# A change to a kernel

A Trainium2 kernel in raw Bass. Each change is traced through the code before it is run; then its result is given, and at the end why.

## The inputs

From the reference program:

~~~python
kernel_name = 'mk_xattn_ffn_d1_seqx_r4_8ee709'
~~~

The reference program's inputs, by name, type and shape:

~~~text
x: float32 [1, 2048, 256]
ctx_1024: float32 [1, 1601, 256]
mask_BxS2_ik0: int32 [1, 1601]
L0_xattn_Wq: float32 [256, 256]
L0_xattn_Wk: float32 [256, 256]
L0_xattn_Wv: float32 [256, 256]
L0_xattn_Wo: float32 [256, 256]
L0_xattn_Wg: float32 [256, 256]
L0_xattn_bg: float32 [256]
L0_ffn_gate_w: float32 [256, 8]
L0_ffn_w1: float32 [8, 256, 128]
L0_ffn_w2: float32 [8, 128, 256]
L0_ffn_w3: float32 [8, 256, 128]
~~~

## The kernel

This version passes the check below. Parts that the changes do not touch are left out, as marked.

~~~python
from contextlib import ExitStack
import numpy as np
import concourse.bass as bass
from concourse import mybir
F32 = mybir.dt.float32
BF16 = mybir.dt.bfloat16
F32R = mybir.dt.float32r
I32 = mybir.dt.int32
U32 = mybir.dt.uint32
ALU = mybir.AluOpType
ACT = mybir.ActivationFunctionType
AX_X = mybir.AxisListType.X
P = 128
TOK, KEYS, D, H, DK = 2048, 1601, 256, 16, 16
E, HID = 8, 128
CH = 512
NC = TOK // CH
TPC = CH // P
NT = TOK // P
KT = (KEYS + P - 1) // P
KD = D // P
KP = 1602
G = H // 4
O_BANK = 7
ORDER = (1, 2, 3, 0)
POS = {c: p for p, c in enumerate(ORDER)}
NSLOT = 2
MASKED = -(2.0 ** 99)
FLOOR = -1.0e20
TINY = 1.0e-30
PASS = 1 / 2.4
READ_ACT, READ_DVE, SIGNAL, DRAIN = 50, 65, 30, 170
RELOAD, SWITCH, HOP, LOAD, PIECE = 107, 0, 2500, 9000, 3000
SPREAD = 0.6
TURN = {"values": 150, "scores": 270, "other": 200}
PAIRED = ("st", "mx",)
IDLE_PRODUCTS = 16
AHEAD = 1000
TOLERANCE = 100
MOST = {"st": 3, "mx": 5}
PATIENCE = {"turn": 1000, "route": 3000, "project": 6000, "weights": 0, "blocks": 4000, "adds": 30000}
EPS = 1e-5
VW = DK + 1
KEYS_LAST = G * (NC - 2)
SETS = ((1,2,3),(0,))
RING = 3
SET_OF = {c: s for s, chunks in enumerate(SETS) for c in chunks}
ROOM = tuple(TPC * len(chunks) for chunks in SETS)
COUNT = tuple(2 * TPC * len(chunks) + E - 1 for chunks in SETS)
PAIRS = [(s, b, min(2, count - b)) for s, count in enumerate(COUNT) for b in range(0, count, 2)]
LAST_PAIR = tuple(sum(-(-count // 2) for count in COUNT[:s + 1]) - 1 for s in range(len(SETS)))
NAMED = 4
WIDE = 2 * TPC + 2
WIDE_NUMBERS = 9
ROW = D + 1
BASE = 2 * P * len(PAIRS)
FILL = 8
FILLS = [(s, r, min(r + FILL, E * ROOM[s] + E - 1)) for s in range(len(SETS)) for r in range(0, E * ROOM[s] + E - 1, FILL)]
FILL_FROM, FILL_EVERY = 62000, 7500
XIN, YOUT, GOT, RING = 3, 8, 4, 2
LAGS = {"bx": 0, "bab": 1, "bh": 2, "by": 3, "bp": 4}
MOVED = LAST_PAIR[-2] + 1
HELD, MATCHES, HELD_Y = 6, 3, YOUT // 2
W_STEP = 3 * D
Q_PARTS = (0, 0, 1)
HALF = P // 2
K_PARTS = (0, 1, 0)
HP = H // 2
GP = 2
ROW_MASK = len(Q_PARTS) * DK
ROW_MAX = HALF - 2
ROWS = HALF
KEYS_OF = ((0, 1), (2,), (3,), ())
FIRST_M = (1, 0, 0, 0)
FIRST_TILE = (0, 8, 12, KT, KT)
ARRIVE = {"x": 5500, "wk": 6800, "wq": 8000, "wv": 12000, "wg": 18000, "ctx": (6800, 8500, 20000, 22000)}
def key_tiles(c):
    return min(TPC * (c + 1), KT)
def key_rows(j):
    return min(P, KEYS - P * j)
def chunk_keys(c):
    return min(CH, KEYS - CH * c)
def unit_width(n, j):
    return CH - max(0, P * (j - TPC * ORDER[n // G]))
def max_pieces(n):
    c, out = ORDER[n // G], []
    for qt in range(TPC):
# ... lines 88 to 90 left out
        if seen > CH:
            pieces = -(-(seen - CH) // CH)
            width = -(-(seen - CH) // (2 * pieces)) * 2
            spans += [(min(CH + width * k, seen - width), width) for k in range(pieces)]
        for slot, (k0, w) in enumerate(spans):
            for h in range(4):
                out.append((qt, h, k0, w, i < KT and k0 + w == seen, slot))
    return out
def freed_by(ex):
    return KEYS_LAST + (4 * W_STEP * (ex + 1) - 1) // (4 * (KP - CH)) // 2
def mate(e):
    return (*e[:-1], e[-1] + 1)
def shares(n, j):
    off, width = CH - unit_width(n, j), unit_width(n, j)
    return [(off, off + width // 2), (off + width // 2, CH)] if j and width > CH // 2 else [(off, CH)]
def early(e):
    return POS[e[3]] == 0 if e[1] == "q" else e[3] in KEYS_OF[0]
def fast(e):
    return early(e) and e[2] == 0
def on_dve(e):
    return e[0] == "norm" and (POS[e[2]] >= 2 if e[1] else POS[e[2]] == 0)
# ... lines 112 to 126 left out
def router(c):
    return [("gT", c, 0), ("gT", c, 1), ("wo", c, 0), ("wo", c, 1), ("bn", 1, c), ("stat", 1, c),
            ("norm", 1, c), ("xT1", c, 0), ("xT1", c, 1), ("logits", c), ("rexp", c), ("rank0", c), ("rank1", c),
            ("rank", c), ("cnt", c), ("wide", c), ("scat", c)] + ([("table", SET_OF[c])] if c == SETS[SET_OF[c]][-1] else [])
def wide_on_dve(c):
    return POS[c] >= 2
def block_steps():
    steps, count = [], len(PAIRS)
    for i in range(count + max(LAGS.values())):
        for kind, lag in LAGS.items():
            if (MOVED if kind == "bp" else 0) <= i - lag < count:
                steps.append((kind, i - lag))
    return steps
def halves():
    return [(c, part) for c in ORDER for part in range(2)]
def kept(c):
    return SET_OF[c] == len(SETS) - 1
def consumer(e):
    kind = e[0]
# ... lines 146 to 151 left out
    if kind in ("v", "xT0", "st", "mT", "by"):
        return "act"
    if kind in ("gT", "xT1"):
        return "act"
    return "dve" if kind in ("gate", "mx", "oT", "wo", "logits", "cnt", "bx", "bab", "bh") else None
def pe_time(e):
    kind = e[0]
# ... lines 159 to 164 left out
    if kind in LAGS:
        return PAIRS[e[1]][2] * {"bx": 260, "bab": 720, "bh": 130, "by": 370, "bp": 960}[kind]
    if kind == "pv":
        q0, q1 = shares(e[2], e[3])[e[4]]
        return 4 * PASS * (q1 - q0) + 60
    return {"sel": 230, "v": 860, "gate": 1720, "wo": 1720, "xT0": 450, "xT1": 450, "gT": 450, "oT": 450, "mT": 230,
            "logits": 900, "cnt": 500}.get(kind, 0)
def read_time(e):
    kind, per = e[0], (1 / 1.2, READ_ACT) if consumer(e) == "act" else (1 / 0.96, READ_DVE)
# ... lines 174 to 181 left out
    if kind in ("v", "logits"):
# ... lines 183 to 186 left out
ALONE = {"bn": ("dve", 750), "stat": ("dve", 1350), "mred": ("dve", 170),
         "rank0": ("dve", 900), "rank1": ("dve", 1200), "rank": ("dve", 1800), "sigmoid": ("act", 3500),
         "ocopy": ("act", 480), "rexp": ("act", 200), "table": ("dve", 3500), "add": ("dve", 1300)}
THEN = {"stat": 1050, "mred": 1100, "mT": 2300, "ws": 2700, "gm": 750, "norm": 4900, "scat": 10400, "bsc": 2520, "wide": 9800}
ADD_POOL = 2300
def make_plan():
    units = [(n, j) for n in range(NC * G) for j in range(key_tiles(ORDER[n // G]))]
    last_unit = {n: u for u, (n, _) in enumerate(units)}
    pieces = {n: len(max_pieces(n)) for n in range(NC * G)}
    scores = [[("st", u, n, j, h) for h in range(4)] for u, (n, j) in enumerate(units)]
    values = []
    for u, (n, j) in enumerate(units):
        values.extend(("pv", u, n, j, part) for part in range(len(shares(n, j))))
        if u == last_unit[n]:
            values.append(("ocopy", n))
    maxima = [[("mx", n, k) for k in range(pieces[n])] for n in range(NC * G)]
    streams = {
# ... lines 204 to 211 left out
        "weights": [[("ws", ex)] for ex in range(E)],
        "loads": [[("bl", i)] for i in range(len(PAIRS))],
        "blocks": [[e] for e in block_steps()],
        "returns": [[("bsc", i)] for i in range(MOVED)],
        "fills": [[("fill", i)] for i in range(len(FILLS))],
        "backs": [[("back", *o)] for o in halves() if not kept(o[0])],
        "adds": [[(kind, *o)] for o in halves() for kind in ("add", "out")],
    }
    total = sum(pe_time(("mx", n, k)) for n in range(NC * G) for k in range(pieces[n]))
    share = [sum(pe_time(("mx", n, k)) for n in range(G * p, G * (p + 1)) for k in range(pieces[n])) / total for p in range(NC)]
    due, before = {}, 0.0
    for p in range(2, NC):
        steps = projections(p)
        before += share[p - 2]
        for i, e in enumerate(steps):
            due[e] = before + share[p - 1] * SPREAD * i / len(steps)
    plan, places, done, others = [], {}, {}, {"pool": [], "sp": []}
    lane, last, column, seen, mode = [0.0, 0.0], 0.0, False, 0.0, "other"
    free = {"act": 0.0, "dve": 0.0, "pool": 0.0}
    bank_free, bank_user = [0.0] * 8, [None] * 8
    loaded, norm, stage_free, kq_count, kq_index = 0.0, None, [0.0, 0.0], 0, {}
    def all_st(n):
        return [("st", last_unit[n], n, key_tiles(ORDER[n // G]) - 1, h) for h in range(4)]
    def needs(e):
        kind = e[0]
        if kind in ("bn", "stat", "norm"):
# ... lines 238 to 267 left out
        if kind == "st":
            return [("mT", e[2]), ("v", e[3])] + ([("pv", e[1] - 2, *units[e[1] - 2], len(shares(*units[e[1] - 2])) - 1)] if e[1] >= 2 else [])
        if kind == "pv":
            out = [("st", e[1], e[2], e[3], h) for h in range(4)]
            return out + ([("ocopy", e[2] - 1)] if e[3] == 0 and e[2] else [])
        if kind == "ocopy":
            u = last_unit[e[1]]
            return [("pv", u, *units[u], len(shares(*units[u])) - 1)] + ([("oT", e[1] - 1)] if e[1] else [])
        if kind == "oT":
            return [("ocopy", e[1])] + ([("gT", ORDER[e[1] // G - 1], 1)] if e[1] % G == 0 and e[1] else [])
# ... lines 278 to 286 left out
            return [("norm", 1, e[1])]
        if kind in ("logits", "rexp", "rank0", "rank1", "rank", "cnt", "wide", "scat"):
            order = ("xT1", "logits", "rexp", "rank0", "rank1", "rank", "cnt", "wide", "scat")
            was = order[order.index(kind) - 1]
            fills = [("fill", i) for i, (s, _, _) in enumerate(FILLS) if s == SET_OF[e[1]]] if kind == "scat" else []
            return [(was, e[1], 1) if was == "xT1" else (was, e[1])] + fills
        if kind == "prologue_end":
            return [("gate", ORDER[-1], 1), ("kq", "q", 1, ORDER[-1]), ("v", KT - 1)]
        if kind == "ws":
            return [("prologue_end",)] + all_st(freed_by(e[1]))
        if kind == "fill":
            return [("xT0", ORDER[0], 1)]
        if kind == "table":
            return [("cnt", SETS[e[1]][-1])]
        if kind == "bl":
            s = PAIRS[e[1]][0]
            return ([("table", s)] + [("scat", c) for c in SETS[s]] + all_st(G * (NC - 1) - 1)
                    + ([("bx", e[1] - XIN)] if e[1] >= XIN else []))
        if kind == "bx":
            return [("bl", e[1])] + ([("bab", e[1] - 2)] if e[1] >= 2 else [])
        if kind == "bab":
            return [("bx", e[1]), ("ws", E - 1)]
        if kind == "bh":
            return [("bab", e[1])]
        if kind == "by":
            if e[1] >= MOVED + HELD_Y:
                return [("bh", e[1]), ("bp", e[1] - HELD_Y)]
            if e[1] >= MOVED:
                slots = (2 * (e[1] - MOVED), 2 * (e[1] - MOVED) + 1)
                return [("bh", e[1])] + [("bsc", i) for i in range(MOVED) if i % YOUT in slots]
            return [("bh", e[1])] + all_st(NC * G - 1) + ([("bsc", e[1] - YOUT)] if e[1] >= YOUT else [])
        if kind == "bp":
            return [("by", e[1]), ("oT", NC * G - 1), ("scat", ORDER[-1])]
        if kind == "bsc":
            return [("by", e[1])]
        if kind == "back":
            return [("bl", len(PAIRS) - 1)] + ([("bsc", i) for i, (s, _, _) in enumerate(PAIRS) if s == SET_OF[e[1]]] + [("pv", len(units) - 1, *units[-1], len(shares(*units[-1])) - 1)] +
                    [("add", *o) for o in halves()[:max(0, halves().index(e[1:]) - GOT + 1)]])
        if kind == "add":
            return [("bp", len(PAIRS) - 1)] if kept(e[1]) else [("back", *e[1:])]
        if kind == "out":
            return [("add", *e[1:])]
        return []
    def arrival(e):
        kind = e[0]
        if kind == "bn" and not e[1]:
            return ARRIVE["x"] if POS[e[2]] == 0 else 20000
        if kind == "kq":
            return ARRIVE["ctx"][e[3]] if e[1] == "k" else ARRIVE["wq"]
        if kind == "fill":
            return FILL_FROM + FILL_EVERY * e[1]
        return {"v": ARRIVE["wv"], "gate": ARRIVE["wg"]}.get(kind, 0)
    def start(e):
        if e[0] in ("bn",) and norm not in (None, e[1:]):
            return None
        if any(d not in done for d in needs(e)):
            return None
        at = max([done[d] for d in needs(e)], default=0.0)
        at = max(at, arrival(e))
        if e in due and seen < due[e] and e not in done:
            return None
        if not pe_time(e):
            return at
        if e[0] == "kq":
            at = max(at, stage_free[kq_count % 2] - pe_time(e))
        if e[0] in ("st", "mx"):
            at = max(at, lane[half(e)], last + 4)
        else:
            at = max(at, *lane)
        if e[0] in PAIRED:
            at = max(at, *lane)
        if consumer(e):
            at = max(at, sorted(bank_free[b] for b in banks(e))[1 if e[0] in PAIRED else 0] + SIGNAL)
# ... lines 360 to 366 left out
            two = e[0] in PAIRED
            if len(held) >= most - two:
                at = max(at, held[most - 1 - two] + SIGNAL)
        if mode != mode_of(e):
            at += SWITCH
        return at
    def banks(e):
        return range(HELD if ("bp", MOVED) in done else 7)
    def serve(engine, at, cost):
        free[engine] = max(free[engine], at) + cost
        return free[engine]
    def on_pool(e, at):
        begin = max(free["pool"], at)
        others["pool"].append((begin, len(plan), e))
        return serve("pool", at, THEN[e[0]])
    def on_sp(e, at):
        others["sp"].append((at, len(plan), e))
    def alone(e, at):
        nonlocal loaded
        kind = e[0]
        if kind == "add" and not kept(e[1]):
            begin = max(free["pool"], at)
            others["pool"].append((begin, len(plan), e))
            return serve("pool", at, ADD_POOL) + 60
        if kind in ALONE:
            at = serve(ALONE[kind][0], at, ALONE[kind][1]) + 60
        if kind == "norm" and on_dve(e):
            return serve("dve", at, 1500) + 60
        if kind == "wide" and wide_on_dve(e[1]):
            return serve("dve", at, 3200) + 60
        if kind in THEN:
            at = on_pool(e, at) + (HOP if kind in ("scat", "bsc") else 60)
        elif kind in ("kload", "qload"):
            on_sp(e, at)
            loaded = max(loaded, at) + LOAD
            at = loaded + HOP
        elif kind in ("bl", "back", "fill"):
            on_sp(e, at)
            at += PIECE + 2500 * (kind == "back")
        elif kind in ("prologue_end", "out"):
            on_sp(e, at)
            at += 10000
        return at
    def put(e, at):
        nonlocal last, column, norm, seen, kq_count, mode
        plan.append(e)
        kind = e[0]
        if kind == "bn":
            norm = e[1:]
        elif kind in ("xT0", "xT1") and e[2] == 1:
            norm = None
        if kind == "mx":
            seen += pe_time(e) / total
        if not pe_time(e):
            done[e] = alone(e, at)
            return
        idle = at > max(last, *lane) + 1
        turned = mode_of(e) != mode
        mode = mode_of(e)
        end = at + pe_time(e) + (TURN[mode] if turned else RELOAD if idle else 0)
        if kind in ("st", "mx"):
            end += 100 if kind == "st" and e[3] >= TPC * ORDER[e[2] // G] else 166 if kind == "mx" and max_pieces(e[1])[e[2]][4] else 0
            lane[half(e)] = end
        else:
            lane[0] = lane[1] = end
        last, column = at, kind == "pv"
        done[e] = end + DRAIN
        engine = consumer(e)
        if e == ("bp", MOVED):
            places[e] = (HELD, bank_user[HELD])
        if engine:
            b = min(banks(e), key=lambda i: (bank_free[i], i))
            places[e] = (b, bank_user[b])
            at = done[e] + SIGNAL
            if kind == "kq":
                ring = kq_count % 2
                kq_index[e[1:]] = ring
                kq_count += 1
                at = serve("act", max(at, stage_free[ring]), 480) + 60
                if early(e):
                    at = serve("dve", at, 600)
                    over = at
                else:
                    at = serve("act", at, 480)
                    begin = max(free["pool"], at)
                    others["pool"].append((begin, len(plan), e))
                    over = serve("pool", at, 1300)
                if not fast(e):
                    on_sp(e, over)
# ... lines 456 to 460 left out
            if kind == "bab":
                wide = PAIRS[e[1]][2] * HID
                at = serve("act", at, wide / 1.2 + 80) + 200
                at = serve("dve", at, 2 * (wide / 0.96 + 120))
            elif kind in ("bx", "bh") or kind == "by" and engine == "dve":
                wide = PAIRS[e[1]][2] * (P if kind == "bh" else D)
                at = serve("act", at, wide / 1.2 + 80) + 200
                at = serve("dve", at, wide / 0.96 + 90)
                if kind == "bh" and e[1] >= MOVED:
                    serve("dve", at, PAIRS[e[1]][2] * 600)
            else:
                at = serve(engine, at, read_time(e))
            bank_free[b], bank_user[b] = at + 100, e
            done[e] = bank_free[b]
# ... lines 475 to 478 left out
    def deadline(name, e, at):
        if name == "maxima" and e[1] >= G * (NC - 1):
            return first_at[e] + 5000
        if name in ("scores", "maxima") and consumer(e) and e[0] != "mT":
            return free[consumer(e)] - pe_time(e) - DRAIN - (AHEAD if name == "scores" else 0)
        if name == "values" and e[0] == "pv":
            more = sum(len(g) for g in streams["scores"] if g[0][1] <= e[1] + 1) if "scores" in streams else 0
            return free["act"] + more * 476 - pe_time(e) - 400
        if name == "project" and loads_made < 4:
            return first_at[e] + 500
# ... lines 489 to 493 left out
    while any(streams.values()):
# ... lines 495 to 509 left out
        _, name, e, at = best
# ... lines 511 to 518 left out
        for one in both:
            put(one, at)
    return plan, units, places, {k: [e for _, _, e in sorted(v)] for k, v in others.items()}
def mode_of(e):
    return {"pv": "values", "st": "scores", "mx": "scores"}.get(e[0], "other")
def half(e):
    return (e[4] if e[0] == "st" else max_pieces(e[1])[e[2]][1]) % 2 if e[0] in ("st", "mx") else 0
def build(nc, x, ctx_t, mask, wq_t, wk_t, wv_t, wo_t, wg_t, bg, gate_w, w1, w2, w3, out):
    plan, units, places, others = make_plan()
    item_at = {}
    for engine in ("act", "dve"):
        item_at.update({e: i for i, e in enumerate([e for e in plan if consumer(e) == engine])})
    kq_at = {e: i for i, e in enumerate([e for e in plan if e[0] == "kq"])}
    kq_list = list(kq_at)
    norm_at = {e[1:]: i for i, e in enumerate([e for e in plan if e[0] == "norm"])}
    last_unit = {n: u for u, (n, _) in enumerate(units)}
    last_st = {e[1]: e for e in plan if e[0] == "st"}
    first_mx = {e[1]: e for e in reversed(plan) if e[0] == "mx"}
    unit_first = {e[1]: e for e in reversed(plan) if e[0] == "st"}
    first_of = {e[2]: e for e in reversed(plan) if e[0] == "st"}
    first_st = next(e for e in plan if e[0] == "st")
    last_sel = [e for e in plan if e[0] == "sel"][-1]
    first_sel = next(e for e in plan if e[0] == "sel")
    last_mx = {e[1]: e for e in plan if e[0] == "mx"}
    early = [e for e in plan if e[0] in ("kq", "v", "xT0", "gate", "sel")]
    early_of = {engine: [e for e in early if consumer(e) == engine][-1] for engine in ("act", "dve")}
    sel_of = {engine: [e for e in plan if e[0] == "sel" and consumer(e) == engine][-1] for engine in ("act", "dve")}
    got_at = {o: i for i, o in enumerate(halves())}
    with ExitStack() as ctx:
        def sb(name, shape, dt, stack=ctx):
            return stack.enter_context(nc.sbuf_tensor(name, shape, dt))
        def sem(name):
            return ctx.enter_context(nc.semaphore(name))
        def scratch(name, shape, dt):
            return nc.dram_tensor(name, shape, dt, kind="Internal").ap()
        k_parts = scratch("k_parts", (2, D, KEYS), F32)
        q_parts = scratch("q_parts", (2, D, TOK), F32)
        sent = [scratch(f"sent{s}", (E * ROOM[s] + E - 1, P, ROW), F32) for s in range(len(SETS))]
        fed = scratch("fed", (BASE + 2 * TOK, D), F32)
        x_sb = sb("x_sb", [P, NT, D], F32)
        gate_sb = sb("gate_sb", [P, NC, TPC * D], F32)
# ... lines 560 to 574 left out
        with ExitStack() as results:
            y_sb = sb("y_sb", [P, YOUT, 2, D], F32, results)
        y_held = sb("y_held", [P, HELD_Y, 2, 2, D], F32R)
        probs = sb("probs", [P, NSLOT, 4, CH], F32)
# ... lines 579 to 655 left out
        which = sb("which", [P, 32], F32)
# ... lines 657 to 668 left out
        idle = probs[:, 1, 0, :]
        got = words[:, 0:GOT * 4 * D].rearrange("p (g k t d) -> p g k t d", g=GOT, k=2, t=2)
        to_i = r_two[:, :, :, :].rearrange("p k t e -> p (k t e)")[:, 0:2 * len(PAIRS)].bitcast(I32)
        row_in = gate_sb[:, ORDER[0]:ORDER[0] + 2, :].rearrange("p c w -> p (c w)")[:, 0:XIN * 2 * ROW].rearrange("p (i k d) -> p i k d", i=XIN, k=2)
# ... lines 673 to 678 left out
        psum = {i: ctx.enter_context(nc.psum_tensor(f"bank{i}", [P, CH], F32)) for i in range(8)}
        def y_part(i, low):
            return y_held[:, (i - MOVED) % HELD_Y, low, 0:PAIRS[i][2], :]
        def y_parts_free(engine, i):
            j = i - MOVED
            if j >= HELD_Y:
                engine.wait_ge(moved, j - HELD_Y + 1)
            else:
                for r in (2 * j, 2 * j + 1):
                    engine.wait_ge(y_stored[r], 16 * sum(PAIRS[o][2] for o in range(r, MOVED, YOUT)))
        def matches_to(i):
            return 1 + sum(PAIRS[o][2] for o in range(MOVED, i + 1))
        def kept_at(t):
            return psum[O_BANK if t < 2 else HELD][:, D * (t % 2):D * (t % 2 + 1)]
        def bank_of(e):
            return psum[places[e][0]]
        def keys_at(b, rows, hp, k0, w):
            side = kaug0[b:b + rows, hp, k0:k0 + w] if k0 < CH else kaug1[b:b + rows, hp, k0 - CH:k0 - CH + w]
            return side
        def made(e):
            return (act_full if consumer(e) == "act" else dve_full), item_at[e] + 1
        def taken(e):
            return (act_read if consumer(e) == "act" else dve_read), item_at[e] + 1
# ... lines 702 to 727 left out
        gate_ready = sem("gate_ready")
        pv_done = sem("pv_done")
        mx_reduced = sem("mx_reduced")
        nm_ready = sem("nm_ready")
# ... lines 732 to 755 left out
        h_hi_ready = sem("h_hi_ready")
        y_stored = [sem(f"y_stored{i}") for i in range(YOUT)]
        got_landed = [sem(f"got_landed{i}") for i in range(GOT)]
        added = sem("added")
        half_added = sem("half_added")
        kept_added = sem("kept_added")
        place_row_ready = sem("place_row_ready")
        matched = sem("matched")
        y_hi_ready = sem("y_hi_ready")
# ... lines 765 to 768 left out
        def xn_user(i):
            second, c = next(k for k, at in norm_at.items() if at == i)
            return ("xT1" if second else "xT0", c, 1)
        def sel_dst(e):
            _, what, c, pair = e
            if what == "q":
                return qaug[0][:, pair, :]
            return kaug0[:, pair, :] if c == 0 else kaug1[:, pair, CH * (c - 1):CH * c]
        def rows_of(c):
            return other_row if POS[c] == NC - 1 else row_sb
        def att_of(c):
            return other_att if POS[c] == NC - 1 else att_all
        def att_cols(c, a, tile):
            t = tile // P
            return att_of(c)[:, 2 * a + t // 2, P * (t % 2):P * (t % 2 + 1)]
        def att_half(c, half):
            return att_of(c)[:, :, 0:D].rearrange("p (a h) (t q) -> p h t a q", h=2, t=2)[:, half]
        def compared(c):
            return (att_of(c)[:, a, 0:TPC * E * E].rearrange("p (t i j) -> p t i j", t=TPC, i=E) for a in (0, 1))
        def normed(second, c):
            return rows_of(c) if second else xn_sb
        def named(table, s, b, engine, most):
            count = min(NAMED, COUNT[s] - b)
            _, values = nc.values_load_multi_w_load_instructions(table[0:1, s, b:b + count], engines=[engine], min_val=0, max_val=most,
                                                                 skip_runtime_bounds_check_because="the table's values are bounded by its last step")
            return {(s, b + k): value for k, value in enumerate(values)}
        def landed(i):
            return row_landed[i % XIN], 16 * sum(PAIRS[o][2] for o in range(i % XIN, i + 1, XIN))
        def wide(c, k, t):
            return (rows_of(c) if k else att_of(c))[:, t, :]
        def widen(engine, c):
            engine.wait_ge(*made(("xT1", c, 1)))
            engine.wait_ge(numbers, WIDE_NUMBERS)
            for k in range(2):
                engine.tensor_scalar((rows_of(c) if k else att_of(c))[:, :, D], to_f[:, 0:TPC], 1.0 if kept(c) else float(BASE + TOK * k + CH * c), None, ALU.add).then_inc(rows_wide, 1)
            for t in range(TPC):
                for k in range(2):
                    engine.tensor_scalar(wide(c, k, t)[:, 0:D], rows_of(c)[:, t, 0:D], wanted[:, k, t:t + 1], None, ALU.mult).then_inc(rows_wide, 1)
        def lower_part(engine, e):
            i, (_, what, m, c) = kq_at[e], e
            w = min(CH, KEYS - CH * c) if what == "k" else CH
            parts = stage[i % 2]
            engine.wait_ge(hi_ready, i + 1)
            if consumer(e) == "act":
                engine.wait_ge(*taken(e))
            left = rest[:, 0:w] if consumer(e) == "act" else bank_of(e)[:, 0:w]
            return engine.tensor_tensor(parts[:, 1, 0:w], left, parts[:, 0, 0:w], ALU.subtract)
        def lower_made(e):
            if consumer(e) == "dve":
                return taken(e)
            return lo_ready, sum(1 for other, i in kq_at.items() if consumer(other) == "act" and i <= kq_at[e])
        def parts_left(e):
            i = kq_at[e]
            return parts_out[i % 2], 16 * sum(1 for o, k in kq_at.items() if not fast(o) and k % 2 == i % 2 and k <= i)
        @block.sync
        def _(sp):
            def tiles(w):
                return w.rearrange("(a p) n -> p a n", p=P)
            def keys_in(c):
                k0, k1 = CH * c, min(CH * (c + 1), KEYS)
                sp.dma_start(ctx_sb[:, :, k0:k1], tiles(ctx_t)[:, :, k0:k1]).then_inc(ld_ctx[c], 16)
            def weights_in(name, dst, src):
                sp.dma_start(dst[:, :, :], tiles(src)).then_inc(ld[name], 16)
            def rows_in(c):
                xv = x.rearrange("(t p) d -> p t d", p=P)
                sp.dma_start(x_sb[:, TPC * c:TPC * (c + 1), :], xv[:, TPC * c:TPC * (c + 1), :]).then_inc(ld_x[c], 16)
# ... lines 835 to 855 left out
            for e in others["sp"]:
# ... lines 857 to 897 left out
                                src = (k_parts[K_PARTS[r]] if what == "k" else q_parts[Q_PARTS[r]])[:, CH * c:CH * c + w]
                                sp.dma_start(dst.bitcast(F32), src.rearrange("(h b d) q -> b d h q", b=2, d=DK)[half][:, hp0:HP]
                                             ).then_inc((k_landed if what == "k" else q_landed)[p], 16)
                elif kind == "prologue_end":
                    for engine in ("act", "dve"):
                        sp.wait_ge(*taken(early_of[engine]))
                    for s in range(2):
                        sp.wait_ge(*parts_left([o for o in kq_list if not fast(o) and kq_at[o] % 2 == s][-1]))
                    for part, name, src in ((0, "w1", w1), (1, "w3", w3)):
                        for a in range(KD):
                            sp.dma_start(w_sb[:, :, a, HID * part:HID * (part + 1)], src[:, P * a:P * (a + 1), :].rearrange("e p h -> p e h")
                                         ).then_inc(ld[name], 16)
                    sp.dma_start(w_sb[:, :, 2, :], w2.rearrange("e h d -> h e d")).then_inc(ld["w2"], 16)
                elif kind == "fill":
                    s, r0, r1 = FILLS[e[1]]
                    if e[1] == 0:
                        sp.wait_ge(none_set, 1)
                    sp.dma_start(sent[s][r0:r1, :, :].rearrange("r p d -> p r d"), none_sb[:, :].unsqueeze(1).to_broadcast([P, r1 - r0, ROW])
                                 ).then_inc(filled_up[s], 16)
                elif kind == "bl":
                    i = e[1]
                    s, b, n = PAIRS[i]
                    if b == 0:
                        sp.wait_ge(table_ready, s + 1)
                        for c in SETS[s]:
                            sp.wait_ge(scattered[c], 16 * 2 * TPC)
                    if i == 0:
                        sp.wait_ge(*made(("logits", ORDER[1])))
                    if i >= XIN:
                        sp.wait_ge(*made(("bx", i - XIN)))
                        sp.wait_ge(going_read, i - XIN + 1)
                    if b % NAMED == 0:
                        from_row.update(named(read_i, s, b, mybir.EngineType.SP, E * ROOM[s] + E - 2))
                    for k in range(n):
                        sp.dma_start(row_in[:, i % XIN, k, :], sent[s][bass.ds(from_row[s, b + k], 1), :, :].rearrange("r p d -> (r p) d")
                                     ).then_inc(row_landed[i % XIN], 16)
                elif kind == "back":
                    _, c, part = e
                    s, g = SET_OF[c], got_at[(c, part)]
                    for r in range(YOUT):
                        sp.wait_ge(y_stored[r], 16 * sum(PAIRS[i][2] for i in range(LAST_PAIR[s] + 1) if i % YOUT == r))
                    if g >= GOT:
                        sp.wait_ge(added, g - GOT + 1)
                    if g == 0:
                        sp.wait_ge(pv_done, len(units))
                    t0 = TPC * c + 2 * part
                    for k in range(2):
                        sp.dma_start(got[:, g % GOT, k, :, :], fed[BASE:BASE + 2 * TOK, :].rearrange("(k t p) d -> k p t d", k=2, p=P)[k][:, t0:t0 + 2, :]
                                     ).then_inc(got_landed[g % GOT], 16)
                elif kind == "out":
                    _, c, part = e
                    t0 = TPC * c + 2 * part
                    if kept(c):
                        sp.wait_ge(kept_added, part + 1)
                    else:
                        sp.wait_ge(added, got_at[(c, part)] + 1)
                    sp.dma_start(out.rearrange("(t p) d -> p t d", p=P)[:, t0:t0 + 2, :], x_sb[:, t0:t0 + 2, :]).then_inc(out_done, 16)
            sp.wait_ge(out_done, 32 * NC)
        @block.gpsimd
        def _(pool):
            def select(dst, src, pattern, base, mult, op, fill):
                return pool.affine_select(out=dst, in_=src, compare_op=op, fill=fill, base=base,
                                          pattern=pattern, channel_multiplier=mult)
            pool.memset(ident[:, :], 0.0).then_inc(consts, 1)
            pool.memset(minus_half[:, :], -0.5).then_inc(consts, 1)
            pool.wait_ge(consts, 2)
            select(ident[:, :], ident[:, :], [[-1, P]], 0, 1, ALU.not_equal, 1.0).then_inc(consts, 1)
            pool.memset(aug_rows.bitcast(F32), 1.0).then_inc(aug_src, 1)
            pool.memset(ones_all.bitcast(F32), 1.0).then_inc(aug_src, 1)
            pool.memset(sel[:, :, :].bitcast(F32), 0.0).then_inc(sel_ready, 1)
            pool.memset(mark[:, :, :].bitcast(F32), 0.0).then_inc(sel_ready, 1)
            marks = mark[:, :, :].bitcast(F32).rearrange("p a (b r) -> p a b r", b=2)
            pool.wait_ge(sel_ready, 2)
            pool.memset(marks[:, 0, :, ROW_MASK:ROW_MASK + 1], 1.0).then_inc(sel_ready, 1)
            pool.memset(marks[0:2, 1, :, ROW_MASK + 1:ROWS], 1.0).then_inc(sel_ready, 1)
            pool.wait_ge(sel_ready, 4)
            pool.memset(marks[0:1, 1, :, ROW_MASK + 1:ROWS], 0.0).then_inc(sel_ready, 1)
            pool.wait_ge(sel_ready, 5)
            pool.memset(marks[0:1, 1, :, ROW_MASK:ROW_MASK + 1], 1.0).then_inc(sel_ready, 1)
            pool.wait_ge(spot_ready, 1)
            places_of = sel[:, :, :].rearrange("p s (b r d) -> p s b r d", b=2, r=HALF // DK)
            own = spot[:, :].rearrange("p (b d) -> p b d", b=2)
            for s, parts in ((0, K_PARTS), (2, Q_PARTS)):
                for part in range(2):
                    for r in (r for r in range(len(parts)) if parts[r] == part):
# ... lines 983 to 1006 left out
            for e in others["pool"]:
# ... lines 1008 to 1023 left out
                        pool.wait_ge(scattered[ORDER[POS[c] - 1]], 16 * 2 * TPC)
                    for t in range(TPC):
                        last = pool.tensor_scalar(normed(second, c)[:, t, 0:D], x_sb[:, TPC * c + t, :], stat2[:, t, 0:1],
                                                  rstd[:, t:t + 1], ALU.subtract, ALU.mult)
                    last.then_inc(xn_ready, 1)
                elif kind == "kq":
                    lower_part(pool, e).then_inc(lo_ready, 1)
                elif kind == "ws":
                    ex = e[1]
                    if ex == 0:
                        for name, times in (("w1", KD), ("w3", KD), ("w2", 1)):
                            pool.wait_ge(ld[name], 16 * times)
                    pool.wait_ge(*made(last_st[last_unit[freed_by(ex)]]))
                    pool.tensor_copy(w_hi[:, ex, :, :], w_sb[:, ex, :, :]).then_inc(w_hi_ready, 1)
                    pool.wait_ge(w_hi_ready, ex + 1)
                    pool.tensor_tensor(w_lo[:, ex, :, :], w_sb[:, ex, :, :], w_hi[:, ex, :, :].bitcast(F32), ALU.subtract).then_inc(w_lo_ready, 1)
                elif kind == "wide" and not wide_on_dve(e[1]):
                    pool.wait_ge(scale_set, POS[e[1]] + 1)
                    widen(pool, e[1])
                elif kind == "scat":
                    c = e[1]
                    s = SET_OF[c]
                    pool.wait_ge(slots_ready, POS[c] + 1)
                    if c == SETS[s][0]:
                        pool.wait_ge(filled_up[s], 16 * sum(1 for o, _, _ in FILLS if o == s))
                    to = sent[s].rearrange("r p d -> (r p) d")
                    for t in range(TPC):
                        for k in range(2):
                            pool.wait_ge(rows_wide, WIDE * POS[c] + 2 * t + k + 3)
                            pool.indirect_dma_start(to, bass.IndirectOffsetOnAxis(ap=slots[:, c, k, t:t + 1], axis=0), wide(c, k, t), None
                                                    ).then_inc(scattered[c], 16)
                    if c == ORDER[-1]:
                        pool.wait_ge(pv_done, len(units))
                        pool.iota(place_i, [[1, CH]], base=1, channel_multiplier=0).then_inc(place_row_ready, 1)
                        pool.wait_ge(place_row_ready, 1)
                        pool.tensor_copy(place_row, place_i).then_inc(place_row_ready, 1)
                elif kind == "add":
                    _, c, part = e
                    g, t0 = got_at[(c, part)], TPC * c + 2 * part
                    view = x_sb[:, t0:t0 + 2, :]
                    pool.wait_ge(*taken(("wo", c, 1)))
                    pool.wait_ge(got_landed[g % GOT], 32 * (g // GOT + 1))
                    pool.tensor_tensor(view, got[:, g % GOT, 0, :, :], view, ALU.add).then_inc(half_added, 1)
                    pool.wait_ge(half_added, g + 1)
                    pool.tensor_tensor(view, got[:, g % GOT, 1, :, :], view, ALU.add).then_inc(added, 1)
                elif kind == "bsc":
                    i, n = e[1], PAIRS[e[1]][2]
                    pool.wait_ge(going_read, i + 1)
                    pool.wait_ge(*taken(("by", i)))
                    for k in range(n):
                        pool.indirect_dma_start(fed, bass.IndirectOffsetOnAxis(ap=going[:, i, k:k + 1], axis=0), y_sb[:, i % YOUT, k, :], None
                                                ).then_inc(y_stored[i % YOUT], 16)
                elif kind == "mred":
                    n = e[1]
                    s = n % 2
                    view = nmax[:, s, :].rearrange("p (t r b) -> p t b r", t=TPC, b=2)
                    pool.wait_ge(mx_reduced, n + 1)
                    if n >= 2:
                        pool.wait_ge(*taken(("mT", n - 2)))
                    pool.tensor_scalar(nmax[:, s, :], rmax[:, s, :], FLOOR, -1.0, ALU.max, ALU.mult).then_inc(nm_step, 1)
                    pool.wait_ge(nm_step, 2 * n + 1)
                    pool.tensor_copy(nmax_b[:, s, :, :, 0, :], view).then_inc(nm_step, 1)
                    pool.wait_ge(nm_step, 2 * n + 2)
                    pool.tensor_tensor(nmax_b[:, s, :, :, 1, :], view, nmax_b[:, s, :, :, 0, :], ALU.subtract).then_inc(nm_ready, 1)
                elif kind == "mT":
                    n = e[1]
                    p, g = n // G, n % G
                    pool.wait_ge(*taken(e))
                    for half in range(2):
                        for part in range(2):
                            row, at = HALF * half + ROW_MAX + part, 4 * half + GP * part
                            pool.dma_start(qaug[p % 2][row:row + 1, GP * g:GP * (g + 1), :].bitcast(F32),
                                         m_row[at:at + GP, :].bitcast(F32)).then_inc(m_landed[n % 4], 16)
# ... lines 1097 to 1110 left out
        def _(act):
# ... lines 1112 to 1116 left out
            act.dma_start(bg_sb[:, :], bg.partition_broadcast(P)).then_inc(ld["bg"], 16)
            for e in plan:
                kind = e[0]
                if kind == "kq":
# ... lines 1121 to 1171 left out
                elif kind == "ocopy":
                    n = e[1]
                    act.wait_ge(pv_done, last_unit[n] + 1)
                    if n >= 1:
                        act.wait_ge(*made(("oT", n - 1)))
                    act.activation(o_sb[:, :], psum[O_BANK][:, :], ACT.Copy).then_inc(o_copied, 1)
                elif kind == "st":
# ... lines 1179 to 1184 left out
                    if u >= NSLOT and e == unit_first[u]:
                        act.wait_ge(pv_done, u - NSLOT + 1)
                    act.wait_ge(*made(e))
                    act.activation(probs[0:rows, u % NSLOT, h, off:CH], bank_of(e)[0:rows, off:CH], ACT.Exp,
# ... lines 1189 to 1223 left out
                elif kind == "by":
                    i, n = e[1], PAIRS[e[1]][2]
                    act.wait_ge(*made(e))
                    if i == 0:
                        act.wait_ge(*made(last_st[last_unit[NC * G - 1]]))
                    if i >= YOUT:
                        act.wait_ge(y_stored[i % YOUT], 16 * sum(PAIRS[o][2] for o in range(i % YOUT, i, YOUT)))
                    act.activation(y_sb[:, i % YOUT, 0:n, :], bank_of(e)[:, 0:n * D].rearrange("p (k d) -> p k d", k=n), ACT.Copy).then_inc(act_read, 1)
        @block.vector
        def _(dve):
            steps = [0]
            def step(ins):
                ins.then_inc(dve_step, 1)
                steps[0] += 1
                dve.wait_ge(dve_step, steps[0])
# ... lines 1239 to 1244 left out
            norms = 0
            for e in plan:
                kind = e[0]
                if consumer(e) == "dve":
# ... lines 1249 to 1321 left out
                elif kind == "wo":
                    _, c, half = e
                    t0 = TPC * c + 2 * half
                    view = x_sb[:, t0:t0 + 2, :]
                    dve.tensor_tensor(view, bank[:, :].rearrange("p (t d) -> p t d", t=2), view,
                                      ALU.add).then_inc(dve_read, 1)
# ... lines 1328 to 1374 left out
                elif kind == "cnt":
                    c = e[1]
                    s = SET_OF[c]
                    dve.wait_ge(numbers, 7)
                    eight = number[:, 0:E]
# ... lines 1380 to 1452 left out
                elif kind == "bh":
# ... lines 1454 to 1459 left out
                    if i >= MOVED:
                        dve.wait_ge(going_read, i + 1)
                        if i == MOVED:
                            dve.wait_ge(place_row_ready, 2)
                            dve.tensor_scalar(no_match[:, :], place_row[:, 0:P], 0.0, None, ALU.is_equal).then_inc(matched, 1)
                        if i >= MOVED + MATCHES:
# ... lines 1466 to 1474 left out
                elif kind == "add" and kept(e[1]):
                    _, c, part = e
                    t0 = TPC * c + 2 * part
                    view = x_sb[:, t0:t0 + 2, :]
                    dve.wait_ge(moved, len(PAIRS) - MOVED)
                    dve.tensor_tensor(view, psum[O_BANK if part == 0 else HELD][:, :].rearrange("p (t d) -> p t d", t=2), view,
                                      ALU.add).then_inc(kept_added, 1)
        @block.tensor
        def _(pe):
            def make(e):
                was = places[e][1]
                if was:
                    pe.wait_ge(*taken(was))
                return bank_of(e)
            def contract(dst, lhs, rhs):
                for a in range(KD):
                    last = pe.matmul(dst, lhs(a), rhs(a), start=(a == 0), stop=(a == KD - 1))
                return last
# ... lines 1493 to 1495 left out
            for _ in range(IDLE_PRODUCTS):
                pe.matmul(psum[O_BANK][:, :], ones[:, 0:P], ones[:, 0:CH], start=True, stop=True)
            for e in plan:
                kind = e[0]
                if kind == "kq":
# ... lines 1501 to 1575 left out
                elif kind == "mx":
# ... lines 1577 to 1598 left out
                    pair, last = [], []
                    for side, o in enumerate((e, mate(e))):
                        b = HALF * side
                        pair.append((make(o), side, b))
                        last.append(pe.matmul(pair[side][0][:, 0:w], qaug[p % 2][b:b + ROW_MAX, hp, P * qt:P * (qt + 1)],
                                              keys_at(b, ROW_MAX, hp, k0, w), start=True, stop=not diagonal))
                    if diagonal:
# ... lines 1606 to 1618 left out
                elif kind == "st":
# ... lines 1620 to 1630 left out
                    pair, last = [], []
                    for side, o in enumerate((e, mate(e))):
                        b = HALF * side
                        pair.append((make(o), side, b))
                        last.append(pe.matmul(pair[side][0][0:r, off:CH], keys_at(b, ROWS, hp, P * j, r),
                                              qaug[p % 2][b:b + ROWS, hp, off:CH], start=True, stop=not diagonal))
# ... lines 1637 to 1644 left out
                elif kind == "pv":
# ... lines 1646 to 1658 left out
                    if part == len(shares(n, j)) - 1:
                        last.then_inc(pv_done, 1)
                elif kind == "oT":
                    n = e[1]
# ... lines 1663 to 1776 left out
def kernel(x, ctx_1024, mask_BxS2_ik0, L0_xattn_Wq, L0_xattn_Wk, L0_xattn_Wv, L0_xattn_Wo, L0_xattn_Wg, L0_xattn_bg,
# ... lines 1778 to 1798 left out
    args = [nc.dram_tensor(k, a.shape, mybir.dt.from_np(a.dtype), kind="ExternalInput").ap() for k, a in arrays.items()]
    out = nc.dram_tensor("out", (TOK, D), F32, kind="ExternalOutput").ap()
# ... lines 1801 to 1804 left out
~~~

## The check

Each version is built for the chip and then run in the instruction-level simulator with its race detector on. The run must end, and the outputs must be finite and agree with the reference within bounds. A version can fail by a data race, a semaphore race, a deadlock, NaN or inf, wrong values, a read of memory that it has not written, or a refusal by the build. The simulator fills memory that was never written with NaN and refuses most reads of bytes that still belong to an earlier tile.

## Change 1, to the kernel above

~~~diff
--- before.py
+++ after.py
@@ -320,7 +320,7 @@
         if kind == "bsc":
             return [("by", e[1])]
         if kind == "back":
-            return [("bl", len(PAIRS) - 1)] + ([("bsc", i) for i, (s, _, _) in enumerate(PAIRS) if s == SET_OF[e[1]]] + [("pv", len(units) - 1, *units[-1], len(shares(*units[-1])) - 1)] +
+            return ([("bsc", i) for i, (s, _, _) in enumerate(PAIRS) if s == SET_OF[e[1]]] + [("pv", len(units) - 1, *units[-1], len(shares(*units[-1])) - 1)] +
                     [("add", *o) for o in halves()[:max(0, halves().index(e[1:]) - GOT + 1)]])
         if kind == "add":
             return [("bp", len(PAIRS) - 1)] if kept(e[1]) else [("back", *e[1:])]
@@ -400,9 +400,13 @@
             on_sp(e, at)
             loaded = max(loaded, at) + LOAD
             at = loaded + HOP
-        elif kind in ("bl", "back", "fill"):
+        elif kind == "back":
+            begin = max(free["pool"], at)
+            others["pool"].append((begin, len(plan), e))
+            at = serve("pool", at, 1100) + PIECE + 2500
+        elif kind in ("bl", "fill"):
             on_sp(e, at)
-            at += PIECE + 2500 * (kind == "back")
+            at += PIECE
         elif kind in ("prologue_end", "out"):
             on_sp(e, at)
             at += 10000
@@ -931,19 +935,6 @@
                     for k in range(n):
                         sp.dma_start(row_in[:, i % XIN, k, :], sent[s][bass.ds(from_row[s, b + k], 1), :, :].rearrange("r p d -> (r p) d")
                                      ).then_inc(row_landed[i % XIN], 16)
-                elif kind == "back":
-                    _, c, part = e
-                    s, g = SET_OF[c], got_at[(c, part)]
-                    for r in range(YOUT):
-                        sp.wait_ge(y_stored[r], 16 * sum(PAIRS[i][2] for i in range(LAST_PAIR[s] + 1) if i % YOUT == r))
-                    if g >= GOT:
-                        sp.wait_ge(added, g - GOT + 1)
-                    if g == 0:
-                        sp.wait_ge(pv_done, len(units))
-                    t0 = TPC * c + 2 * part
-                    for k in range(2):
-                        sp.dma_start(got[:, g % GOT, k, :, :], fed[BASE:BASE + 2 * TOK, :].rearrange("(k t p) d -> k p t d", k=2, p=P)[k][:, t0:t0 + 2, :]
-                                     ).then_inc(got_landed[g % GOT], 16)
                 elif kind == "out":
                     _, c, part = e
                     t0 = TPC * c + 2 * part
@@ -1057,6 +1048,20 @@
                         pool.iota(place_i, [[1, CH]], base=1, channel_multiplier=0).then_inc(place_row_ready, 1)
                         pool.wait_ge(place_row_ready, 1)
                         pool.tensor_copy(place_row, place_i).then_inc(place_row_ready, 1)
+                elif kind == "back":
+                    _, c, part = e
+                    s, g = SET_OF[c], got_at[(c, part)]
+                    for r in range(YOUT):
+                        pool.wait_ge(y_stored[r], 16 * sum(PAIRS[i][2] for i in range(LAST_PAIR[s] + 1) if i % YOUT == r))
+                    if g >= GOT:
+                        pool.wait_ge(added, g - GOT + 1)
+                    if g == 0:
+                        pool.wait_ge(place_row_ready, 2)
+                        pool.wait_ge(pv_done, len(units))
+                    t0 = TPC * c + 2 * part
+                    for k in range(2):
+                        pool.dma_start(got[:, g % GOT, k, :, :], fed[BASE:BASE + 2 * TOK, :].rearrange("(k t p) d -> k p t d", k=2, p=P)[k][:, t0:t0 + 2, :]
+                                     ).then_inc(got_landed[g % GOT], 16)
                 elif kind == "add":
                     _, c, part = e
                     g, t0 = got_at[(c, part)], TPC * c + 2 * part
~~~

### Trace

1. The diff, hunk by hunk.
 - `needs("back")`: `("bl", len(PAIRS) - 1)` is dropped. The bsc, last-pv and add terms stay, and the parentheses balance.
 - `alone`: "back" now goes to `others["pool"]` with cost 1100. "bl" and "fill" stay on SP.
 - SP loop: the back branch goes, with its waits on `y_stored`, `added` and `pv_done`, and two DMAs per half into `got`, incrementing `got_landed`.
 - Pool loop: the same branch appears with `pool.` calls, plus `pool.wait_ge(place_row_ready, 2)` at g == 0.

2. Constants. COUNT[0] = 2·4·3+7 = 31, giving 16 pairs. COUNT[1] = 15, giving 8 pairs. LAST_PAIR = (15, 23), MOVED = 16, and there are 24 pairs. Chunks 1, 2, 3 are not kept, so backs have g = 0..5 with GOT = 4. Chunk 0 is kept.

3. Can the g = 0 back stand on Pool's queue ahead of the `scat` of chunk 0, which raises `place_row_ready`? That would be a self-deadlock.
 - The back needs bsc(15), which needs by(15).
 - `block_steps` at i = 18 emits bx(18), bab(17), bh(16), by(15), and the blocks stream is taken in order. So bx(16), bx(17) and bx(18) precede by(15).
 - bx(16) needs bl(16), which needs `("scat", c)` for SETS[1] = (0,).
 - `begin` for Pool events is `max(free["pool"], at)` and `serve` raises `free` by a positive cost, so the sort keeps plan order: scat(0), then bsc(15), then back. The iota and tensor_copy are already ahead, and the count of 2 is reachable.

4. The other waits of the first trip, g = 0.
 - `y_stored[r]` for i ≤ 15: each r has pairs r and r+8. r = 0..6 expect 16·4 = 64. r = 7 has pair 15, of size 1, so 16·3 = 48. Only `bsc` increments these, for exactly those pairs, and all sixteen are earlier on Pool.
 - `pv_done` ≥ len(units) comes from PE. The scat(0) branch already waits for it on Pool, so this adds no new dependence.

5. Trips with g ≥ 4. For g = 4, `added` ≥ 1 needs add g = 0. `halves()[:4-4+1]` holds half 0, so add(0) is placed before back(4). For g = 5, the wait is for 2 and the slice holds halves 0 and 1. Each add begins before its `done` time, so it sits earlier on Pool. Add(0) waits `got_landed[0]` ≥ 32, met by the two DMAs of back(0). Back(4) takes slot 0 to 64 only after `added` ≥ 1, so increments of two users of one semaphore do not mix. Slot 0 is overwritten only after both adds of g = 0 have read it.

6. Could SP now hang? Without the bl(23) requirement, an `out` may be sorted ahead of bl(19..23). That `out` waits for `added`, which needs Pool's back and add. Those need bsc(0..15), hence bx(18) at most, hence bl(18). bl(18) has an earlier time than the out, whose `at` is the add's done time. Nothing in the chain to `added` needs bl(19) or later, so SP is only delayed. Pool blocking on `got_landed` holds back nothing that PE needs: all bsc, scat and the place row are already past. Kept adds run on DVE. This closes without a cycle.

7. What did SP's position after bl(23) order for the bytes of `got` = `words[:, 0:4096]`? It covered these:
 - `scattered[0]`, waited at bl(16);
 - `table_ready`;
 - `made(bx(20))` and `going_read` ≥ 21;
 - SP's own reads of `read_i` through pair 22.

 The declarations of `words`, `place_i`, `place_row` and `read_i` are partly left out, so each aliasing possibility has to be tested by its users.

8. Sources of scatter 0 (`other_row`, `other_att`). If they alias `words`, the indirect DMAs read them until `scattered[0]` reaches 16·8 = 128. Pool does not wait for that directly in back. The chain is: SP waits it at bl(16); the row lands; PE performs bx(16), then by(15) later in its order; ACT reads by(15); Pool waits `taken(("by", 15))` in bsc(15); back follows. The order holds.

9. `place_i`. The iota waits `pv_done`, which suggests it lies in space shared with the values. Its last reader is `pool.tensor_copy(place_row, place_i)`. Consecutive Pool instructions are not a barrier between Q7 cores, and a DMA issued behind a copy needs a completion wait. `place_row_ready` ≥ 2 is exactly that copy's completion, so this closes.

10. `place_row`. DVE reads it at bh(16), `no_match[:, :], place_row[:, 0:P]`, and presumably for later matches in lines left out. Bh(16) on DVE may now be unfinished when back(0) lands. Does `place_row` overlap `got`? The old guard reached DVE work only around bx(20). Bh(21..23) come afterwards, so a place row in `got` used by those matches would already have been overwritten unordered in the passing version. That inference rests on the unseen match lines, so it leaves some doubt. The same reasoning covers other buffers used for each pair up to 23.

11. `read_i`. SP loads registers from it at pairs 16, 18, 20 and 22, and the last two may now run beside the backs. the `st` events bl(0) needs only `all_st(G * (NC - 1) - 1)`, so `table_ready` ≥ 1 lets table 0 be built and read before the last phase's pv finish. `got` and `place_i` both wait for the last pv, so their space holds pv operands. `read_i` is one indexed tensor `[0:1, s, b]` live during pv, so it fits outside that space. The declaration is not printed, so this stays an inference.

12. Source and operands. `fed` rows from BASE on are written by the bsc scatters; all `y_stored` totals are waited before the read, so HBM is ordered by full completion counts. The DMA is [128, 2, 256] fp32 from DRAM to SBUF. The Trainium skill lets GpSimd issue plain copies through SWDGE, even where a dtype relabel would be a cast. There is no PSUM operand. Per DMA there are about 256 runs of 1 KiB, a small descriptor load.

13. `x_sb`. Add writes tiles of chunks 1..3 after `taken(("wo", c, 1))`. Their norm and bn readers finished before scat(c), so before bsc. DVE's kept adds touch chunk 0 only. `out` still waits for `added` or `kept_added`.

14. Weighing. No cycle is found, and semaphore totals agree. The riskiest new access is the Pool DMA into `got` while DVE and SP still work on pairs 19 to 23. Against the copy that reads `place_i` and against scatter 0 it is closed by `pool.wait_ge(place_row_ready, 2)`, together with the chain through `taken(("by", 15))`. What remains is a possible data race through an unseen alias in `words`. The forecast is a pass.

Verdict before the run: it passes the check (chance of passing: 85 in 100).

### Result

The version passed the check.

## Why change 1 passed

A near version failed with a data race:

~~~text
RaceCondition: Single-core race (core 0)
WRITE(probs) without proper synchronization with prior op READ(probs) which is Pool instruction #295, but this WRITE is only synchronized with Pool instructions through #294. The current op is SDMA packets on SWDGE queue 0 (qPoolDynamic) engines 0,1,2,3,4,5,6,7,8,9,10,11,12,13,14,15 (#127 on engine 0).
Prior Instruction I-1250 :  PL TensorCopy wait:S[place_row_ready]>=1 out=[dt.float32@o_sb_set:[[512, 128], [1, 512]]] in=[dt.int32@probs_set:[[4096, 128], [1, 512]]]  update:S[place_row_ready]++1
[cut]
~~~

From that version to this one:

~~~diff
--- before.py
+++ after.py
@@ -1057,4 +1057,5 @@
                         pool.wait_ge(added, g - GOT + 1)
                     if g == 0:
+                        pool.wait_ge(place_row_ready, 2)
                         pool.wait_ge(pv_done, len(units))
                     t0 = TPC * c + 2 * part
~~~

The change is most fragile where Pool's first "back" DMA fills `got`, a view of `words`. `place_i` lies in the same bytes: the near version's message puts the WRITE on `probs` and the prior read, `PL TensorCopy`, on `probs_set`. Its wait on `place_row_ready` identifies it as `pool.tensor_copy(place_row, place_i)`.

On Pool that copy precedes the first back in program order. The DMA queue, however, was ordered only through Pool instruction #294, while the copy is #295. The near version already had `pool.wait_ge(pv_done, len(units))`, which covers PE's use of the space but not this Pool read. Its only difference is the missing `pool.wait_ge(place_row_ready, 2)`. The iota raises that semaphore to 1 and the copy to 2, so 2 is the copy's own completion.

The rule comes from the message. Backs g = 1 to 5 are issued behind the same wait.

In the kernel before the change, SP issued these DMAs after pair 23's load. Their order after the copy likely came through `going_read` and DVE's `dve.wait_ge(place_row_ready, 2)` at pair MOVED. The line raising `going_read` is left out.

On a chip. No chip run of this version is shown, and a pass in the simulator leaves that open.

The trace in hindsight. The forecast was right. Step 9 decided it: it asked who last reads `place_i` and closed on `place_row_ready` reaching 2, the copy's completion. The near version's message confirms the suspected overlap.



Recounted: 16 + 8 pairs, `y_stored` targets of 64 and 48, `got_landed` 32 then 64, table reads at pairs 16, 18, 20 and 22.

Step 10's doubt about `place_row` is settled: the message places it in `o_sb_set`, not `probs_set`. The pass also settles, for the simulator, the doubts about `read_i` and the matches of later pairs. Steps 7, 10 and 11 leaned on left-out declarations or match lines.

To carry over. When a DMA moves from another engine's queue to the queue of the engine whose compute instruction last read the destination's bytes, check for a wait that covers that reader's completion or an explicit drain, since earlier program order on that engine does not supply it.
